# A change to a kernel

A Trainium2 kernel in Tile for eight cores. Each change is traced through the code before it is run; then its result is given, and at the end why.

## The inputs

From the reference program:

~~~python
kernel_name = 'mk_prb_d1_jaxref_r4_0041d0'
~~~

The reference program's inputs, by name, type and shape, before any split over the cores:

~~~text
L0_attn_x: bfloat16 [4, 2048, 256]
L0_attn_w_q: bfloat16 [256, 256]
L0_attn_w_k: bfloat16 [256, 256]
L0_attn_w_v: bfloat16 [256, 256]
L0_attn_w_o: bfloat16 [256, 256]
L0_ffn_weight: bfloat16 [256, 256]
L0_ffn_bias: bfloat16 [256]
L0_ffn_delta_w: bfloat16 [256, 8]
L0_ffn_delta_act: bfloat16 [1]
~~~

## The kernel

This version passes the check below.

~~~python
import math
import concourse.bass as bass
import concourse.tile as tile
from concourse import mybir
F32 = mybir.dt.float32
BF16 = mybir.dt.bfloat16
I16 = mybir.dt.int16
I32 = mybir.dt.int32
ALU = mybir.AluOpType
ACTF = mybir.ActivationFunctionType
AX = mybir.AxisListType
N_CORES = 8
HEADS, HD, D = 16, 16, 256
OWN = 1024
NKT = 16
NPAIR = 8
LN2 = math.log(2.0)
QSCALE = 0.25 * 128.0 / LN2
EXP_SCALE = LN2 / 128.0
MARGIN = 70.0
SHIFTS = (0, 43, 85)
def dve_unit(n):
    return False
def input_shard_spec():
    return {"L0_attn_x": (("core_a", "core_b"), None, None)}
def kernel(tc, ins, outs):
    nc = tc.nc
    out = outs[0]
    xf = ins["L0_attn_x"][:, :, :].flatten_outer_dims()
    pid = nc.sync.partition_id()
    cst = tc.alloc_tile_pool(name="cst", bufs=1)
    wrk = tc.alloc_tile_pool(name="wrk", bufs=3)
    pp = tc.alloc_tile_pool(name="pp", bufs=6)
    ps_s = tc.alloc_tile_pool(name="ps_s", bufs=3, space=bass.MemoryType.PSUM)
    ps_o = tc.alloc_tile_pool(name="ps_o", bufs=2, space=bass.MemoryType.PSUM)
    pools = [ps_o, ps_s, pp, wrk, cst]
    def misc_ps(shape, dtype=F32):
        return ps_o.tile(shape, dtype, tag="o", name="misc")
    x_sb = cst.tile([128, 16, D], BF16, name="x_sb")
    own0 = nc.sync.snap((pid % 2) * OWN)
    oth0 = nc.sync.snap(OWN - (pid % 2) * OWN)
    for g in range(4):
        base = own0 if g < 2 else oth0
        rows = xf[bass.ds(base + (g % 2) * 512, 512), :]
        nc.sync.dma_start(
            out=x_sb[:, g * 4 : g * 4 + 4, :],
            in_=rows.rearrange("(t p) d -> p t d", p=128),
        )
    wraw = {}
    for nm in ("w_k", "w_q", "w_v", "w_o"):
        t = cst.tile([128, 2, D], BF16, name=nm)
        nc.scalar.dma_start(out=t[:], in_=ins["L0_attn_" + nm][:, :].rearrange("(c p) i -> p c i", p=128))
        wraw[nm] = t
    wf_raw = cst.tile([128, 2, D], BF16, name="wf_raw")
    nc.gpsimd.dma_start(out=wf_raw[:], in_=ins["L0_ffn_weight"][:, :].rearrange("(c p) i -> p c i", p=128))
    dw = cst.tile([128, 2, 8], BF16, name="dw")
    nc.gpsimd.dma_start(out=dw[:], in_=ins["L0_ffn_delta_w"][:, :].rearrange("(c p) i -> p c i", p=128))
    bias_sb = cst.tile([1, D], BF16, name="bias_sb")
    nc.gpsimd.dma_start(out=bias_sb[:], in_=ins["L0_ffn_bias"][:].rearrange("(a i) -> a i", a=1))
    da = cst.tile([128, 1], BF16, name="da")
    nc.gpsimd.dma_start(out=da[:], in_=ins["L0_ffn_delta_act"][:].rearrange("(a i) -> a i", a=1).to_broadcast([128, 1]))
    ones_f = cst.tile([128, 128], F32, name="ones_f")
    nc.gpsimd.memset(ones_f[:], 1.0)
    id_f = cst.tile([128, 128], F32, name="id_f")
    nc.gpsimd.affine_select(out=id_f[:], in_=ones_f[:], compare_op=ALU.is_equal, fill=0.0, base=0,
                            pattern=[[-1, 128]], channel_multiplier=1)
    ident = cst.tile([128, 128], BF16, name="ident")
    nc.vector.tensor_copy(ident[:], id_f[:])
    eps_t = cst.tile([128, 1], F32, name="eps_t")
    nc.gpsimd.memset(eps_t[:], 1e-5)
    tiny_t = cst.tile([128, 1], F32, name="tiny_t")
    nc.gpsimd.memset(tiny_t[:], 1e-18)
    ones512 = cst.tile([128, 512], BF16, name="ones512")
    nc.gpsimd.memset(ones512[:], 1.0)
    e_k = cst.tile([128, 64], BF16, name="e_k")
    nc.gpsimd.memset(e_k[:], 0.0)
    nc.gpsimd.memset(e_k[0:1, 16:17], 1.0)
    nc.gpsimd.memset(e_k[0:1, 48:49], 1.0)
    sel = cst.tile([128, 2, 17], BF16, name="sel")
    for j in range(2):
        nc.vector.tensor_add(sel[:, j, :], ident[:, 32 * j : 32 * j + 17], ident[:, 64 + 32 * j : 64 + 32 * j + 17])
    v_sb = cst.tile([128, NKT, HEADS, 32], BF16, name="v_sb")
    nc.gpsimd.memset(v_sb[:], 1.0)
    wqt = cst.tile([128, 2, HEADS, 32], BF16, name="wqt")
    wkt = cst.tile([128, 2, HEADS, 32], BF16, name="wkt")
    nc.gpsimd.memset(wqt[:], 0.0)
    nc.gpsimd.memset(wkt[:], 0.0)
    cpl = cst.tile([128, 8, HEADS, 32], BF16, name="cpl")
    nc.gpsimd.memset(cpl[:], 0.0)
    xn_bf = cst.tile([128, 16, D], BF16, name="xn_bf")
    mv = cst.tile([128, 16, 2], F32, name="mv")
    rstd = cst.tile([128, 16], F32, name="rstd")
    nbias = cst.tile([128, 16], F32, name="nbias")
    xt = cst.tile([128, 2, 2048], BF16, name="xt")
    def layernorm(g):
        for t in range(4 * g, 4 * g + 4):
            st = wrk.tile([128, 6], F32, tag="bn", name="st")
            nc.vector.bn_stats(st[:], x_sb[:, t, :])
            nc.vector.bn_aggr(mv[:, t, :], st[:])
        sl = slice(4 * g, 4 * g + 4)
        lnv = wrk.tile([128, 4], F32, tag="lnv", name="lnv")
        nc.scalar.activation(lnv[:], mv[:, sl, 1], ACTF.Ln, bias=eps_t[:])
        nc.scalar.activation(rstd[:, sl], lnv[:], ACTF.Exp, scale=-0.5)
        nc.vector.scalar_tensor_tensor(nbias[:, sl], mv[:, sl, 0], -1.0, rstd[:, sl], op0=ALU.mult, op1=ALU.mult)
        for t in range(4 * g, 4 * g + 4):
            nc.vector.tensor_scalar(xn_bf[:, t, :], x_sb[:, t, :], rstd[:, t : t + 1], nbias[:, t : t + 1],
                                    op0=ALU.mult, op1=ALU.add)
        for fc in range(2):
            tp = misc_ps([128, 512], BF16)
            for i in range(4):
                nc.tensor.transpose(tp[:, i * 128 : (i + 1) * 128],
                                    xn_bf[:, 4 * g + i, fc * 128 : (fc + 1) * 128], ident[:])
            nc.vector.tensor_copy(xt[:, fc, g * 512 : (g + 1) * 512], tp[:])
    def transpose_w(src):
        tp = misc_ps([128, 2, D], BF16)
        for fc in range(2):
            for c in range(2):
                nc.tensor.transpose(tp[:, fc, c * 128 : (c + 1) * 128], src[:, c, fc * 128 : (fc + 1) * 128], ident[:])
        return tp
    def pad_heads(dst, tp):
        for fc in range(2):
            nc.vector.tensor_copy(dst[:, fc, :, 0:16], tp[:, fc, :].rearrange("p (h d) -> p h d", h=HEADS))
    pad_heads(wkt, transpose_w(wraw["w_k"]))
    pad_heads(wqt, transpose_w(wraw["w_q"]))
    def simple_t(nm):
        t = cst.tile([128, 2, D], BF16, name=nm + "t")
        nc.vector.tensor_copy(t[:], transpose_w(wraw[nm])[:])
        return t
    wqf = simple_t("w_q")
    wkf = simple_t("w_k")
    wvt = simple_t("w_v")
    for g in range(4):
        layernorm(g)
    k2 = cst.tile([128, HEADS, 16], F32, name="k2")
    q2 = cst.tile([128, 8, HEADS], F32, name="q2")
    def norms2(wt, t, dst):
        ps = misc_ps([128, D])
        for fc in range(2):
            nc.tensor.matmul(ps[:], lhsT=xt[:, fc, t * 128 : (t + 1) * 128], rhs=wt[:, fc, :], start=fc == 0, stop=fc == 1)
        sq = wrk.tile([128, D], F32, tag="sq", name="sq")
        nc.scalar.activation(sq[:], ps[:], ACTF.Square)
        nc.vector.tensor_reduce(dst, sq[:].rearrange("p (h d) -> p h d", h=HEADS), axis=AX.X, op=ALU.add)
    def shifts():
        kmx = cst.tile([128, HEADS], F32, name="kmx")
        nc.vector.tensor_reduce(kmx[:], k2[:], axis=AX.X, op=ALU.max)
        tp = misc_ps([16, 128])
        nc.tensor.transpose(tp[:], kmx[:], id_f[:])
        km1 = cst.tile([16, 1], F32, name="km1")
        nc.vector.tensor_reduce(km1[:], tp[:], axis=AX.X, op=ALU.max)
        kd = cst.tile([16, 16], F32, name="kd")
        nc.vector.tensor_scalar_mul(kd[:], id_f[0:16, 0:16], km1[:])
        kb = misc_ps([128, 16])
        nc.tensor.matmul(kb[:], lhsT=ones_f[0:16, :], rhs=kd[:], start=True, stop=True)
        lnk = cst.tile([128, HEADS], F32, name="lnk")
        nc.scalar.activation(lnk[:], kb[:], ACTF.Ln, bias=tiny_t[:])
        lnq = cst.tile([128, 8, HEADS], F32, name="lnq")
        nc.scalar.activation(lnq[:], q2[:], ACTF.Ln, bias=tiny_t[:])
        nc.vector.tensor_add(lnq[:], lnq[:], lnk[:].unsqueeze(1).to_broadcast([128, 8, HEADS]))
        nc.scalar.activation(lnq[:], lnq[:], ACTF.Exp, scale=0.5)
        nc.vector.tensor_scalar(cpl[:, :, :, 16], lnq[:], -1.0, 4.0 * MARGIN, op0=ALU.mult, op1=ALU.add)
    for t in range(16):
        norms2(wkf, t, k2[:, :, t])
        if t < 8:
            norms2(wqf, t, q2[:, t, :])
    shifts()
    qts, kts = [], []
    for p in range(NPAIR):
        qts.append(cst.tile([128, OWN], BF16, name=f"qt{p}"))
        kts.append(cst.tile([128, OWN], BF16, name=f"kt{p}"))
    xt_kt = xt[:].rearrange("p f (a b t) -> p f a b t", b=2, t=128)
    def proj_k(p, m, eng):
        ps = misc_ps([128, 512])
        for c in range(2):
            o = ps[64 * c : 64 * c + 64, :]
            for fc in range(2):
                nc.tensor.matmul(o, lhsT=wkt[:, fc, 2 * p : 2 * p + 2, :].rearrange("p h d -> p (h d)"),
                                 rhs=xt_kt[:, fc, 4 * m : 4 * m + 4, c, :], start=fc == 0, stop=False)
            nc.tensor.matmul(o, lhsT=e_k[:], rhs=ones512[:], start=False, stop=True)
        dst = kts[p][:, m * 512 : (m + 1) * 512]
        if eng == "act":
            nc.scalar.copy(dst, ps[:])
        else:
            nc.vector.tensor_copy(dst, ps[:])
    def proj_q(p, qb, eng):
        ps = misc_ps([128, 512])
        for c in range(2):
            o = ps[64 * c : 64 * c + 64, :]
            for fc in range(2):
                nc.tensor.matmul(o, lhsT=wqt[:, fc, 2 * p : 2 * p + 2, :].rearrange("p h d -> p (h d)"),
                                 rhs=xt[:, fc, qb * 512 : (qb + 1) * 512], start=fc == 0, stop=fc == 1)
                if fc == 1:
                    continue
                for t in range(4):
                    nc.tensor.matmul(o[:, t * 128 : (t + 1) * 128],
                                     lhsT=cpl[:, qb * 4 + t, 2 * p : 2 * p + 2, :].rearrange("p h d -> p (h d)"),
                                     rhs=ident[:], start=False, stop=False)
        dst = qts[p][:, qb * 512 : (qb + 1) * 512]
        if eng == "act":
            nc.scalar.mul(dst, ps[:], QSCALE)
        else:
            nc.vector.tensor_scalar_mul(dst, ps[:], QSCALE)
    def proj_v(k2, eng):
        ps = misc_ps([128, 2, D])
        for i in range(2):
            kt = 2 * k2 + i
            for fc in range(2):
                nc.tensor.matmul(ps[:, i, :], lhsT=xt[:, fc, kt * 128 : (kt + 1) * 128], rhs=wvt[:, fc, :],
                                 start=fc == 0, stop=fc == 1)
        src = ps[:].rearrange("p k (h d) -> p (k h) d", h=HEADS)
        dst = v_sb[:, 2 * k2 : 2 * k2 + 2, :, 0:16].rearrange("p k h d -> p (k h) d")
        if eng == "act":
            nc.scalar.copy(dst, src)
        else:
            nc.vector.tensor_copy(dst, src)
    proj_k(0, 0, "dve")
    proj_q(0, 0, "act")
    proj_k(0, 1, "act")
    for k in range(8):
        proj_v(k, "act" if k % 2 else "dve")
    wot = simple_t("w_o")
    def fp4_quant(xs, dst_q, n):
        mg = wrk.tile([128, n], I32, tag="mg", name="mg", bufs=2)
        nc.vector.tensor_single_scalar(mg[:], xs.bitcast(I32), 0x7F800000, op=ALU.bitwise_and)
        mgf = wrk.tile([128, n], F32, tag="mgf", name="mgf", bufs=2)
        nc.vector.tensor_scalar(mgf[:], mg[:].bitcast(F32), 1.0, 1.5 * 2.0**22, op0=ALU.max, op1=ALU.mult)
        nc.gpsimd.tensor_add(xs, xs, mgf[:])
        nc.gpsimd.tensor_sub(dst_q, xs, mgf[:])
    def block_scale(src3, nb, scale_out, inv_out, fac):
        am = wrk.tile([128, nb], F32, tag="am", name="am")
        nc.vector.tensor_reduce(am[:], src3, axis=AX.X, op=ALU.max, apply_absolute_value=True)
        nc.vector.tensor_scalar_max(am[:], am[:], 1e-30)
        ei = wrk.tile([128, nb], I32, tag="ei", name="ei")
        nc.vector.tensor_single_scalar(ei[:], am[:].bitcast(I32), 0x7F800000, op=ALU.bitwise_and)
        nc.vector.tensor_scalar_mul(scale_out, ei[:].bitcast(F32), 0.25)
        sf = wrk.tile([128, nb], F32, tag="sf", name="sf")
        if fac is None:
            nc.vector.tensor_copy(sf[:], scale_out)
        elif fac.shape[-1] == 1:
            nc.vector.tensor_scalar_mul(sf[:], scale_out, fac)
        else:
            nc.vector.tensor_mul(sf[:], scale_out, fac)
        nc.vector.reciprocal(inv_out, sf[:])
        return sf
    def exp2_tanh(dst, src, n):
        a = wrk.tile([128, n], F32, tag="et", name="et")
        nc.scalar.activation(a[:], src, ACTF.Exp, scale=8.0)
        nc.vector.tensor_scalar_add(a[:], a[:], 1.0)
        nc.vector.reciprocal(a[:], a[:])
        nc.vector.tensor_scalar(a[:], a[:], -LN2, 0.5 * LN2, op0=ALU.mult, op1=ALU.add)
        nc.scalar.activation(dst, a[:], ACTF.Exp)
    fac_a = cst.tile([128, 1], F32, name="fac_a")
    exp2_tanh(fac_a[:], da[:], 1)
    fac_w = cst.tile([128, 16], F32, name="fac_w")
    exp2_tanh(fac_w[:], dw[:].rearrange("p c b -> p (c b)"), 16)
    wfq = cst.tile([128, 2, D], BF16, name="wfq")
    wft = cst.tile([128, 2, D], BF16, name="wft")
    def ffn_weight():
        n = 2 * D
        w32 = wrk.tile([128, n], F32, tag="xs", name="w32", bufs=2)
        src3 = wf_raw[:].rearrange("p c (b k) -> p (c b) k", k=32)
        sc = wrk.tile([128, 16], F32, tag="sc", name="sc")
        inv = wrk.tile([128, 16], F32, tag="inv", name="inv")
        sf = block_scale(src3, 16, sc[:], inv[:], fac_w[:])
        w3 = w32[:].rearrange("p (b k) -> p b k", k=32)
        nc.vector.tensor_mul(w3, src3, inv[:].unsqueeze(2).to_broadcast([128, 16, 32]))
        nc.gpsimd.tensor_scalar(w32[:], w32[:], 6.0, -6.0, op0=ALU.min, op1=ALU.max)
        q = wrk.tile([128, n], F32, tag="q", name="q", bufs=2)
        fp4_quant(w32[:], q[:], n)
        nc.vector.tensor_scalar_mul(sf[:], sf[:], fac_a[:])
        nc.vector.tensor_mul(wfq[:].rearrange("p c (b k) -> p (c b) k", k=32), q[:].rearrange("p (b k) -> p b k", k=32),
                             sf[:].unsqueeze(2).to_broadcast([128, 16, 32]))
        nc.vector.tensor_copy(wft[:], transpose_w(wfq)[:])
    xq_t = cst.tile([128, 2, OWN], BF16, name="xq_t")
    def ffn_act(t2):
        n = 2 * D
        xs = wrk.tile([128, n], F32, tag="xs", name="xs", bufs=2)
        for i in range(2):
            t = 2 * t2 + i
            nc.gpsimd.tensor_scalar(xs[:, i * D : (i + 1) * D], x_sb[:, t, :], rstd[:, t : t + 1], nbias[:, t : t + 1],
                                    op0=ALU.mult, op1=ALU.add)
        x3 = xs[:].rearrange("p (b k) -> p b k", k=32)
        sc = wrk.tile([128, 16], F32, tag="sc", name="sc")
        inv = wrk.tile([128, 16], F32, tag="inv", name="inv")
        block_scale(x3, 16, sc[:], inv[:], fac_a[:])
        nc.gpsimd.tensor_mul(x3, x3, inv[:].unsqueeze(2).to_broadcast([128, 16, 32]))
        nc.gpsimd.tensor_scalar(xs[:], xs[:], 6.0, -6.0, op0=ALU.min, op1=ALU.max)
        q = wrk.tile([128, n], F32, tag="q", name="q", bufs=2)
        fp4_quant(xs[:], q[:], n)
        xq = wrk.tile([128, n], BF16, tag="xq", name="xq", bufs=2)
        nc.gpsimd.tensor_mul(xq[:].rearrange("p (b k) -> p b k", k=32), q[:].rearrange("p (b k) -> p b k", k=32),
                             sc[:].unsqueeze(2).to_broadcast([128, 16, 32]))
        tp = misc_ps([128, 2, D], BF16)
        for fc in range(2):
            for i in range(2):
                nc.tensor.transpose(tp[:, fc, i * 128 : (i + 1) * 128],
                                    xq[:, i * D + fc * 128 : i * D + (fc + 1) * 128], ident[:])
        nc.vector.tensor_copy(xq_t[:, :, t2 * D : (t2 + 1) * D], tp[:])
    units = [(qb, p, kt) for qb in range(2) for p in range(NPAIR) for kt in range(NKT)]
    s_tiles, p_tiles, o_tiles = {}, {}, {}
    recips = cst.tile([128, 16, 4, 2], F32, name="recips")
    lsum = cst.tile([128, 16, 4, 2], F32, name="lsum")
    attn = [cst.tile([128, 4, D], BF16, name=f"attn{qb}") for qb in range(2)]
    def emit_qk(n):
        qb, p, kt = units[n]
        c, i = kt % 2, kt // 2
        s = ps_s.tile([128, 2, 512], F32, tag="s", name="s")
        s_tiles[n] = s
        for j in range(2):
            r = slice(64 * c + 32 * j, 64 * c + 32 * j + 32)
            nc.tensor.matmul(s[:, j, :], lhsT=kts[p][r, i * 128 : (i + 1) * 128],
                             rhs=qts[p][r, qb * 512 : (qb + 1) * 512], start=True, stop=True)
    def emit_exp(n):
        s = s_tiles.pop(n)
        pt = pp.tile([128, 2, 512], BF16, tag="p", name="pt")
        nc.scalar.activation(pt[:], s[:], ACTF.Exp, scale=EXP_SCALE)
        p_tiles[n] = pt
    def emit_pv(n):
        qb, p, kt = units[n]
        c = kt % 2
        if kt == 0:
            o_tiles[(qb, p)] = ps_o.tile([128, 512], F32, tag="o", name="o_acc")
        o = o_tiles[(qb, p)]
        pt = p_tiles.pop(n)
        for j in range(2):
            r = slice(32 * (2 * c + j), 32 * (2 * c + j) + 32)
            nc.tensor.matmul(o[r, :], lhsT=v_sb[:, kt, 2 * p + j, :], rhs=pt[:, j, :],
                             start=kt < 2, stop=kt >= NKT - 2)
    def emit_norm(qb, p):
        o = o_tiles.pop((qb, p))
        osb = wrk.tile([128, 512], BF16, tag="osb", name="osb", bufs=2)
        nc.vector.tensor_copy(osb[:], o[:])
        nt = misc_ps([128, 4, 2, 17])
        for c in range(4):
            nc.tensor.matmul(nt[:, c, :, :].rearrange("p a b -> p (a b)"), lhsT=osb[:, c * 128 : (c + 1) * 128],
                             rhs=sel[:].rearrange("p a b -> p (a b)"), start=True, stop=True)
        rc = recips[:, qb * 8 + p, :, :]
        ls = lsum[:, qb * 8 + p, :, :]
        nc.vector.tensor_scalar_max(ls, nt[:, :, :, 16], 1e-36)
        nc.vector.reciprocal(rc, ls)
        nc.vector.tensor_mul(
            attn[qb][:, :, 2 * p * HD : (2 * p + 2) * HD].rearrange("p c (a b) -> p c a b", a=2),
            nt[:, :, :, 0:16], rc.unsqueeze(3).to_broadcast([128, 4, 2, 16]))
    every = [cst.tile([128, N_CORES, 4, D], BF16, name=f"every{qb}") for qb in range(2)]
    mine = [cst.tile([128, 4, D], BF16, name=f"mine{qb}") for qb in range(2)]
    out_v = out[:, :, :].flatten_outer_dims().rearrange("(r q c p) d -> q p r c d", r=N_CORES, q=2, c=4, p=128)
    def emit_out(qb):
        for c in range(4):
            tp = misc_ps([128, 2, 128], BF16)
            for fc in range(2):
                nc.tensor.transpose(tp[:, fc, :], attn[qb][:, c, fc * 128 : (fc + 1) * 128], ident[:])
            at = wrk.tile([128, 2, 128], BF16, tag="at", name="at")
            nc.vector.tensor_copy(at[:], tp[:])
            tok = slice((qb * 4 + c) * 128, (qb * 4 + c + 1) * 128)
            ps = misc_ps([128, D])
            for fc in range(2):
                nc.tensor.matmul(ps[:], lhsT=xq_t[:, fc, tok], rhs=wft[:, fc, :], start=fc == 0, stop=False)
            nc.tensor.matmul(ps[:], lhsT=ones512[0:1, 0:128], rhs=bias_sb[:], start=False, stop=False)
            for fc in range(2):
                nc.tensor.matmul(ps[:], lhsT=at[:, fc, :], rhs=wot[:, fc, :], start=False, stop=fc == 1)
            nc.vector.tensor_add(mine[qb][:, c, :], ps[:], x_sb[:, qb * 4 + c, :])
        with tc.collective(replica_groups=[list(range(N_CORES))], shared_outs=[every[qb][:]], sems=1) as cc:
            (recv,) = cc.sems
            inc = cc.remote_dma_broadcast_einops(
                every[qb][:].rearrange("p r c d -> p r (c d)"), mine[qb][:].rearrange("p c d -> p (c d)"),
                remote_sem=recv, repeat="R p f -> S p R f")
            cc.wait_inc(recv, inc, acquire=[every[qb][:]])
        for r in range(N_CORES):
            eng = (nc.sync, nc.scalar)[r % 2]
            eng.dma_start(out=out_v[qb][:, r, :, :], in_=every[qb][:, r, :, :])
    side = {}
    def at(qb, p, kt, fn):
        side.setdefault((qb, p, kt), []).append(fn)
    for p in range(1, NPAIR):
        at(0, p - 1, 3, lambda p=p: proj_k(p, 0, "dve"))
        at(0, p - 1, 5, lambda p=p: proj_k(p, 1, "dve"))
        at(0, p - 1, 7, lambda p=p: proj_q(p, 0, "dve"))
    for p in range(NPAIR):
        at(0, p, 9, lambda p=p: proj_q(p, 1, "dve"))
    at(0, 1, 11, ffn_weight)
    for t2 in range(4):
        at(0, 2 + t2, 11, lambda t2=t2: ffn_act(t2))
    LOOK = 3
    nu = len(units)
    for n in range(LOOK):
        emit_qk(n)
    for n in range(nu):
        emit_exp(n)
        if n + LOOK < nu:
            emit_qk(n + LOOK)
        emit_pv(n)
        qb, p, kt = units[n]
        for fn in side.pop((qb, p, kt), []):
            fn()
        if kt == NKT - 1:
            emit_norm(qb, p)
            if p == NPAIR - 1:
                emit_out(qb)
    for pl in pools:
        pl.release()
~~~

## The check

Each version is built for the chip and then run in the instruction-level simulator with its race detector on. The run must end, and the outputs must be finite and agree with the reference within bounds. A version can fail by a data race, a semaphore race, a deadlock, NaN or inf, wrong values, a read of memory that it has not written, or a refusal by the build. The simulator fills memory that was never written with NaN and refuses most reads of bytes that still belong to an earlier tile. Tile gives a tile its slot at its first write; tiles of one tag take their slots in the order in which the code first writes them, while other ready work may be reordered; a deadlock over slots is found when the kernel is built.

## Change 1, to the kernel above

~~~diff
--- before.py
+++ after.py
@@ -19,8 +19,10 @@
 EXP_SCALE = LN2 / 128.0
 MARGIN = 70.0
 SHIFTS = (0, 43, 85)
-def dve_unit(n):
-    return False
+Y_BIAS = 16045.7606
+D_KTS = (1, 4, 7, 10, 13)
+GROUPS5 = (((0, 2), 1), ((3, 5), 4), ((6, 8), 7), ((9, 11), 10), ((12, 14, 15), 13))
+GROUPS4 = (((0, 2, 12), 1), ((3, 5, 13), 4), ((6, 8, 14), 7), ((9, 11, 15), 10))
 def input_shard_spec():
     return {"L0_attn_x": (("core_a", "core_b"), None, None)}
 def kernel(tc, ins, outs):
@@ -30,12 +32,17 @@
     pid = nc.sync.partition_id()
     cst = tc.alloc_tile_pool(name="cst", bufs=1)
     wrk = tc.alloc_tile_pool(name="wrk", bufs=3)
-    pp = tc.alloc_tile_pool(name="pp", bufs=6)
-    ps_s = tc.alloc_tile_pool(name="ps_s", bufs=3, space=bass.MemoryType.PSUM)
-    ps_o = tc.alloc_tile_pool(name="ps_o", bufs=2, space=bass.MemoryType.PSUM)
-    pools = [ps_o, ps_s, pp, wrk, cst]
+    pp = tc.alloc_tile_pool(name="pp", bufs=7)
+    pd = tc.alloc_tile_pool(name="pd", bufs=3)
+    ps_a = tc.alloc_tile_pool(name="ps_a", bufs=2, space=bass.MemoryType.PSUM)
+    ps_d = tc.alloc_tile_pool(name="ps_d", bufs=3, space=bass.MemoryType.PSUM)
+    ps_o = tc.alloc_tile_pool(name="ps_o", bufs=1, space=bass.MemoryType.PSUM)
+    pools = [ps_o, ps_d, ps_a, pd, pp, wrk, cst]
+    nc.scalar.preload_act_table_set("natural_log_exp_and_others")
     def misc_ps(shape, dtype=F32):
-        return ps_o.tile(shape, dtype, tag="o", name="misc")
+        return ps_d.tile(shape, dtype, tag="d", name="misc")
+    def big_ps(shape):
+        return ps_a.tile(shape, F32, tag="a", name="big")
     x_sb = cst.tile([128, 16, D], BF16, name="x_sb")
     own0 = nc.sync.snap((pid % 2) * OWN)
     oth0 = nc.sync.snap(OWN - (pid % 2) * OWN)
@@ -87,7 +94,6 @@
     nc.gpsimd.memset(wkt[:], 0.0)
     cpl = cst.tile([128, 8, HEADS, 32], BF16, name="cpl")
     nc.gpsimd.memset(cpl[:], 0.0)
-    xn_bf = cst.tile([128, 16, D], BF16, name="xn_bf")
     mv = cst.tile([128, 16, 2], F32, name="mv")
     rstd = cst.tile([128, 16], F32, name="rstd")
     nbias = cst.tile([128, 16], F32, name="nbias")
@@ -102,15 +108,16 @@
         nc.scalar.activation(lnv[:], mv[:, sl, 1], ACTF.Ln, bias=eps_t[:])
         nc.scalar.activation(rstd[:, sl], lnv[:], ACTF.Exp, scale=-0.5)
         nc.vector.scalar_tensor_tensor(nbias[:, sl], mv[:, sl, 0], -1.0, rstd[:, sl], op0=ALU.mult, op1=ALU.mult)
+        xn_bf = wrk.tile([128, 4, D], BF16, tag="xn", name="xn_bf", bufs=2)
         for t in range(4 * g, 4 * g + 4):
-            nc.vector.tensor_scalar(xn_bf[:, t, :], x_sb[:, t, :], rstd[:, t : t + 1], nbias[:, t : t + 1],
+            nc.vector.tensor_scalar(xn_bf[:, t - 4 * g, :], x_sb[:, t, :], rstd[:, t : t + 1], nbias[:, t : t + 1],
                                     op0=ALU.mult, op1=ALU.add)
         for fc in range(2):
             tp = misc_ps([128, 512], BF16)
             for i in range(4):
                 nc.tensor.transpose(tp[:, i * 128 : (i + 1) * 128],
-                                    xn_bf[:, 4 * g + i, fc * 128 : (fc + 1) * 128], ident[:])
-            nc.vector.tensor_copy(xt[:, fc, g * 512 : (g + 1) * 512], tp[:])
+                                    xn_bf[:, i, fc * 128 : (fc + 1) * 128], ident[:])
+            nc.scalar.copy(xt[:, fc, g * 512 : (g + 1) * 512], tp[:])
     def transpose_w(src):
         tp = misc_ps([128, 2, D], BF16)
         for fc in range(2):
@@ -162,35 +169,34 @@
         norms2(wkf, t, k2[:, :, t])
         if t < 8:
             norms2(wqf, t, q2[:, t, :])
-    shifts()
     qts, kts = [], []
     for p in range(NPAIR):
         qts.append(cst.tile([128, OWN], BF16, name=f"qt{p}"))
         kts.append(cst.tile([128, OWN], BF16, name=f"kt{p}"))
     xt_kt = xt[:].rearrange("p f (a b t) -> p f a b t", b=2, t=128)
-    def proj_k(p, m, eng):
-        ps = misc_ps([128, 512])
-        for c in range(2):
-            o = ps[64 * c : 64 * c + 64, :]
+    def proj_k(p):
+        ps = big_ps([128, 2, 512])
+        for m in range(2):
             for fc in range(2):
-                nc.tensor.matmul(o, lhsT=wkt[:, fc, 2 * p : 2 * p + 2, :].rearrange("p h d -> p (h d)"),
-                                 rhs=xt_kt[:, fc, 4 * m : 4 * m + 4, c, :], start=fc == 0, stop=False)
-            nc.tensor.matmul(o, lhsT=e_k[:], rhs=ones512[:], start=False, stop=True)
-        dst = kts[p][:, m * 512 : (m + 1) * 512]
-        if eng == "act":
-            nc.scalar.copy(dst, ps[:])
-        else:
-            nc.vector.tensor_copy(dst, ps[:])
+                for c in range(2):
+                    nc.tensor.matmul(ps[64 * c : 64 * c + 64, m, :],
+                                     lhsT=wkt[:, fc, 2 * p : 2 * p + 2, :].rearrange("p h d -> p (h d)"),
+                                     rhs=xt_kt[:, fc, 4 * m : 4 * m + 4, c, :], start=fc == 0, stop=False)
+            for c in range(2):
+                nc.tensor.matmul(ps[64 * c : 64 * c + 64, m, :], lhsT=e_k[:], rhs=ones512[:], start=False, stop=True)
+        nc.scalar.copy(kts[p][:], ps[:].rearrange("p a b -> p (a b)"))
     def proj_q(p, qb, eng):
         ps = misc_ps([128, 512])
-        for c in range(2):
-            o = ps[64 * c : 64 * c + 64, :]
-            for fc in range(2):
+        for fc in range(2):
+            for c in range(2):
+                o = ps[64 * c : 64 * c + 64, :]
                 nc.tensor.matmul(o, lhsT=wqt[:, fc, 2 * p : 2 * p + 2, :].rearrange("p h d -> p (h d)"),
                                  rhs=xt[:, fc, qb * 512 : (qb + 1) * 512], start=fc == 0, stop=fc == 1)
-                if fc == 1:
-                    continue
-                for t in range(4):
+            if fc == 1:
+                continue
+            for t in range(4):
+                for c in range(2):
+                    o = ps[64 * c : 64 * c + 64, :]
                     nc.tensor.matmul(o[:, t * 128 : (t + 1) * 128],
                                      lhsT=cpl[:, qb * 4 + t, 2 * p : 2 * p + 2, :].rearrange("p h d -> p (h d)"),
                                      rhs=ident[:], start=False, stop=False)
@@ -199,32 +205,39 @@
             nc.scalar.mul(dst, ps[:], QSCALE)
         else:
             nc.vector.tensor_scalar_mul(dst, ps[:], QSCALE)
-    def proj_v(k2, eng):
-        ps = misc_ps([128, 2, D])
-        for i in range(2):
-            kt = 2 * k2 + i
+    def proj_v(k4):
+        ps = big_ps([128, 4, D])
+        for i in range(4):
+            kt = 4 * k4 + i
             for fc in range(2):
                 nc.tensor.matmul(ps[:, i, :], lhsT=xt[:, fc, kt * 128 : (kt + 1) * 128], rhs=wvt[:, fc, :],
                                  start=fc == 0, stop=fc == 1)
         src = ps[:].rearrange("p k (h d) -> p (k h) d", h=HEADS)
-        dst = v_sb[:, 2 * k2 : 2 * k2 + 2, :, 0:16].rearrange("p k h d -> p (k h) d")
-        if eng == "act":
-            nc.scalar.copy(dst, src)
-        else:
-            nc.vector.tensor_copy(dst, src)
-    proj_k(0, 0, "dve")
-    proj_q(0, 0, "act")
-    proj_k(0, 1, "act")
-    for k in range(8):
-        proj_v(k, "act" if k % 2 else "dve")
+        dst = v_sb[:, 4 * k4 : 4 * k4 + 4, :, 0:16].rearrange("p k h d -> p (k h) d")
+        nc.scalar.copy(dst, src)
+    v_x = cst.tile([128, len(D_KTS), 2, HEADS, 32], BF16, name="v_x")
+    def scaled_v(i):
+        for z in range(2):
+            nc.gpsimd.tensor_scalar(v_x[:, i, z, :, :], v_sb[:, D_KTS[i], :, :], 2.0 ** (-SHIFTS[z + 1] / 128.0), 0.0,
+                                    op0=ALU.mult, op1=ALU.add)
+    for k in range(4):
+        proj_v(k)
+    for i in range(len(D_KTS)):
+        scaled_v(i)
+    for p in range(NPAIR):
+        proj_k(p)
+    shifts()
+    proj_q(0, 0, "dve")
     wot = simple_t("w_o")
     def fp4_quant(xs, dst_q, n):
-        mg = wrk.tile([128, n], I32, tag="mg", name="mg", bufs=2)
+        mg = wrk.tile([128, n], I32, tag="mg", name="mg", bufs=1)
         nc.vector.tensor_single_scalar(mg[:], xs.bitcast(I32), 0x7F800000, op=ALU.bitwise_and)
-        mgf = wrk.tile([128, n], F32, tag="mgf", name="mgf", bufs=2)
+        mgf = wrk.tile([128, n], F32, tag="mgf", name="mgf", bufs=1)
         nc.vector.tensor_scalar(mgf[:], mg[:].bitcast(F32), 1.0, 1.5 * 2.0**22, op0=ALU.max, op1=ALU.mult)
         nc.gpsimd.tensor_add(xs, xs, mgf[:])
         nc.gpsimd.tensor_sub(dst_q, xs, mgf[:])
+        yield
+        yield
     def block_scale(src3, nb, scale_out, inv_out, fac):
         am = wrk.tile([128, nb], F32, tag="am", name="am")
         nc.vector.tensor_reduce(am[:], src3, axis=AX.X, op=ALU.max, apply_absolute_value=True)
@@ -261,15 +274,22 @@
         sc = wrk.tile([128, 16], F32, tag="sc", name="sc")
         inv = wrk.tile([128, 16], F32, tag="inv", name="inv")
         sf = block_scale(src3, 16, sc[:], inv[:], fac_w[:])
+        nc.vector.tensor_scalar_mul(sf[:], sf[:], fac_a[:])
         w3 = w32[:].rearrange("p (b k) -> p b k", k=32)
-        nc.vector.tensor_mul(w3, src3, inv[:].unsqueeze(2).to_broadcast([128, 16, 32]))
+        nc.gpsimd.tensor_mul(w3, src3, inv[:].unsqueeze(2).to_broadcast([128, 16, 32]))
         nc.gpsimd.tensor_scalar(w32[:], w32[:], 6.0, -6.0, op0=ALU.min, op1=ALU.max)
+        yield
+        yield
+        yield
         q = wrk.tile([128, n], F32, tag="q", name="q", bufs=2)
-        fp4_quant(w32[:], q[:], n)
-        nc.vector.tensor_scalar_mul(sf[:], sf[:], fac_a[:])
-        nc.vector.tensor_mul(wfq[:].rearrange("p c (b k) -> p (c b) k", k=32), q[:].rearrange("p (b k) -> p b k", k=32),
+        yield from fp4_quant(w32[:], q[:], n)
+        nc.gpsimd.tensor_mul(wfq[:].rearrange("p c (b k) -> p (c b) k", k=32), q[:].rearrange("p (b k) -> p b k", k=32),
                              sf[:].unsqueeze(2).to_broadcast([128, 16, 32]))
+        yield
+        yield
+        yield
         nc.vector.tensor_copy(wft[:], transpose_w(wfq)[:])
+        yield
     xq_t = cst.tile([128, 2, OWN], BF16, name="xq_t")
     def ffn_act(t2):
         n = 2 * D
@@ -278,57 +298,98 @@
             t = 2 * t2 + i
             nc.gpsimd.tensor_scalar(xs[:, i * D : (i + 1) * D], x_sb[:, t, :], rstd[:, t : t + 1], nbias[:, t : t + 1],
                                     op0=ALU.mult, op1=ALU.add)
+        yield
         x3 = xs[:].rearrange("p (b k) -> p b k", k=32)
         sc = wrk.tile([128, 16], F32, tag="sc", name="sc")
         inv = wrk.tile([128, 16], F32, tag="inv", name="inv")
         block_scale(x3, 16, sc[:], inv[:], fac_a[:])
         nc.gpsimd.tensor_mul(x3, x3, inv[:].unsqueeze(2).to_broadcast([128, 16, 32]))
         nc.gpsimd.tensor_scalar(xs[:], xs[:], 6.0, -6.0, op0=ALU.min, op1=ALU.max)
+        yield
+        yield
+        yield
         q = wrk.tile([128, n], F32, tag="q", name="q", bufs=2)
-        fp4_quant(xs[:], q[:], n)
+        yield from fp4_quant(xs[:], q[:], n)
         xq = wrk.tile([128, n], BF16, tag="xq", name="xq", bufs=2)
         nc.gpsimd.tensor_mul(xq[:].rearrange("p (b k) -> p b k", k=32), q[:].rearrange("p (b k) -> p b k", k=32),
                              sc[:].unsqueeze(2).to_broadcast([128, 16, 32]))
+        yield
+        yield
         tp = misc_ps([128, 2, D], BF16)
         for fc in range(2):
             for i in range(2):
                 nc.tensor.transpose(tp[:, fc, i * 128 : (i + 1) * 128],
                                     xq[:, i * D + fc * 128 : i * D + (fc + 1) * 128], ident[:])
         nc.vector.tensor_copy(xq_t[:, :, t2 * D : (t2 + 1) * D], tp[:])
-    units = [(qb, p, kt) for qb in range(2) for p in range(NPAIR) for kt in range(NKT)]
-    s_tiles, p_tiles, o_tiles = {}, {}, {}
+        yield
     recips = cst.tile([128, 16, 4, 2], F32, name="recips")
     lsum = cst.tile([128, 16, 4, 2], F32, name="lsum")
     attn = [cst.tile([128, 4, D], BF16, name=f"attn{qb}") for qb in range(2)]
-    def emit_qk(n):
-        qb, p, kt = units[n]
+    def qk(ps_ap, qb, p, kt, j):
         c, i = kt % 2, kt // 2
-        s = ps_s.tile([128, 2, 512], F32, tag="s", name="s")
-        s_tiles[n] = s
+        r = slice(64 * c + 32 * j, 64 * c + 32 * j + 32)
+        nc.tensor.matmul(ps_ap, lhsT=kts[p][r, i * 128 : (i + 1) * 128],
+                         rhs=qts[p][r, qb * 512 : (qb + 1) * 512], start=True, stop=True)
+    class Group:
+        def __init__(self, qb, p, akts, dkt, first, last):
+            self.qb, self.p, self.akts, self.dkt, self.first, self.last = qb, p, akts, dkt, first, last
+            self.pa, self.pd = [], None
+    groups = []
+    for b in range(16):
+        gl = GROUPS5 if b % 2 else GROUPS4
+        for gi, (ak, dk) in enumerate(gl):
+            groups.append(Group(b // NPAIR, b % NPAIR, ak, dk, gi == 0, gi == len(gl) - 1))
+    steps = [(g, a) for g in range(len(groups)) for a in range(len(groups[g].akts))]
+    a_ps, d_ps = {}, {}
+    o_tiles = {}
+    def emit_qk_a(s):
+        g, a = steps[s]
+        G = groups[g]
+        t = ps_a.tile([128, 2, 512], F32, tag="a", name="s_a")
+        a_ps[s] = t
         for j in range(2):
-            r = slice(64 * c + 32 * j, 64 * c + 32 * j + 32)
-            nc.tensor.matmul(s[:, j, :], lhsT=kts[p][r, i * 128 : (i + 1) * 128],
-                             rhs=qts[p][r, qb * 512 : (qb + 1) * 512], start=True, stop=True)
-    def emit_exp(n):
-        s = s_tiles.pop(n)
+            qk(t[:, j, :], G.qb, G.p, G.akts[a], j)
+        if a < 2:
+            t = ps_d.tile([128, 512], F32, tag="d", name="s_d")
+            d_ps[s] = t
+            qk(t[:], G.qb, G.p, G.dkt, a)
+    def emit_exp(s):
+        g, a = steps[s]
+        G = groups[g]
         pt = pp.tile([128, 2, 512], BF16, tag="p", name="pt")
-        nc.scalar.activation(pt[:], s[:], ACTF.Exp, scale=EXP_SCALE)
-        p_tiles[n] = pt
-    def emit_pv(n):
-        qb, p, kt = units[n]
-        c = kt % 2
-        if kt == 0:
-            o_tiles[(qb, p)] = ps_o.tile([128, 512], F32, tag="o", name="o_acc")
-        o = o_tiles[(qb, p)]
-        pt = p_tiles.pop(n)
-        for j in range(2):
-            r = slice(32 * (2 * c + j), 32 * (2 * c + j) + 32)
-            nc.tensor.matmul(o[r, :], lhsT=v_sb[:, kt, 2 * p + j, :], rhs=pt[:, j, :],
-                             start=kt < 2, stop=kt >= NKT - 2)
-    def emit_norm(qb, p):
+        nc.scalar.activation(pt[:], a_ps.pop(s)[:], ACTF.Exp, scale=EXP_SCALE)
+        G.pa.append(pt)
+        if a < 2:
+            if a == 0:
+                G.pd = [pd.tile([128, 2, 512], I16, tag=f"y{z}", name=f"y{z}") for z in range(3)]
+            y = G.pd
+            nc.vector.tensor_scalar(y[0][:, a, :], d_ps.pop(s)[:], Y_BIAS, 0.0, op0=ALU.add, op1=ALU.max)
+            if a == 1:
+                for z in (1, 2):
+                    nc.vector.tensor_single_scalar(y[z][:], y[0][:], SHIFTS[z], op=ALU.add)
+    def emit_pv(g):
+        G = groups[g]
+        if G.first:
+            o_tiles[(G.qb, G.p)] = ps_o.tile([128, 512], F32, tag="o", name="o_acc")
+        o = o_tiles[(G.qb, G.p)]
+        ops = [(v_sb[:, kt], pt[:]) for kt, pt in zip(G.akts, G.pa)]
+        d = D_KTS.index(G.dkt)
+        for z in range(3):
+            ops.append((v_sb[:, G.dkt] if z == 0 else v_x[:, d, z - 1], G.pd[z][:].bitcast(BF16)))
+        n = len(ops)
+        for k, (v, pt) in enumerate(ops):
+            c = k % 2
+            for j in range(2):
+                r = slice(32 * (2 * c + j), 32 * (2 * c + j) + 32)
+                nc.tensor.matmul(o[r, :], lhsT=v[:, 2 * G.p + j, :], rhs=pt[:, j, :],
+                                 start=G.first and k < 2, stop=G.last and k >= n - 2)
+        G.pa, G.pd = [], None
+    def norm_copy(qb, p):
         o = o_tiles.pop((qb, p))
         osb = wrk.tile([128, 512], BF16, tag="osb", name="osb", bufs=2)
         nc.vector.tensor_copy(osb[:], o[:])
+        return osb
+    def norm_rest(qb, p, osb):
         nt = misc_ps([128, 4, 2, 17])
         for c in range(4):
             nc.tensor.matmul(nt[:, c, :, :].rearrange("p a b -> p (a b)"), lhsT=osb[:, c * 128 : (c + 1) * 128],
@@ -343,21 +404,23 @@
     every = [cst.tile([128, N_CORES, 4, D], BF16, name=f"every{qb}") for qb in range(2)]
     mine = [cst.tile([128, 4, D], BF16, name=f"mine{qb}") for qb in range(2)]
     out_v = out[:, :, :].flatten_outer_dims().rearrange("(r q c p) d -> q p r c d", r=N_CORES, q=2, c=4, p=128)
-    def emit_out(qb):
-        for c in range(4):
-            tp = misc_ps([128, 2, 128], BF16)
-            for fc in range(2):
-                nc.tensor.transpose(tp[:, fc, :], attn[qb][:, c, fc * 128 : (fc + 1) * 128], ident[:])
-            at = wrk.tile([128, 2, 128], BF16, tag="at", name="at")
-            nc.vector.tensor_copy(at[:], tp[:])
-            tok = slice((qb * 4 + c) * 128, (qb * 4 + c + 1) * 128)
-            ps = misc_ps([128, D])
-            for fc in range(2):
-                nc.tensor.matmul(ps[:], lhsT=xq_t[:, fc, tok], rhs=wft[:, fc, :], start=fc == 0, stop=False)
-            nc.tensor.matmul(ps[:], lhsT=ones512[0:1, 0:128], rhs=bias_sb[:], start=False, stop=False)
-            for fc in range(2):
-                nc.tensor.matmul(ps[:], lhsT=at[:, fc, :], rhs=wot[:, fc, :], start=False, stop=fc == 1)
-            nc.vector.tensor_add(mine[qb][:, c, :], ps[:], x_sb[:, qb * 4 + c, :])
+    def out_tile(qb, c):
+        tp = misc_ps([128, 2, 128], BF16)
+        for fc in range(2):
+            nc.tensor.transpose(tp[:, fc, :], attn[qb][:, c, fc * 128 : (fc + 1) * 128], ident[:])
+        at = wrk.tile([128, 2, 128], BF16, tag="at", name="at")
+        nc.vector.tensor_copy(at[:], tp[:])
+        yield
+        tok = slice((qb * 4 + c) * 128, (qb * 4 + c + 1) * 128)
+        ps = misc_ps([128, D])
+        for fc in range(2):
+            nc.tensor.matmul(ps[:], lhsT=xq_t[:, fc, tok], rhs=wft[:, fc, :], start=fc == 0, stop=False)
+        nc.tensor.matmul(ps[:], lhsT=ones512[0:1, 0:128], rhs=bias_sb[:], start=False, stop=False)
+        for fc in range(2):
+            nc.tensor.matmul(ps[:], lhsT=at[:, fc, :], rhs=wot[:, fc, :], start=False, stop=fc == 1)
+        nc.vector.tensor_add(mine[qb][:, c, :], ps[:], x_sb[:, qb * 4 + c, :])
+        yield
+    def send(qb):
         with tc.collective(replica_groups=[list(range(N_CORES))], shared_outs=[every[qb][:]], sems=1) as cc:
             (recv,) = cc.sems
             inc = cc.remote_dma_broadcast_einops(
@@ -365,35 +428,54 @@
                 remote_sem=recv, repeat="R p f -> S p R f")
             cc.wait_inc(recv, inc, acquire=[every[qb][:]])
         for r in range(N_CORES):
-            eng = (nc.sync, nc.scalar)[r % 2]
-            eng.dma_start(out=out_v[qb][:, r, :, :], in_=every[qb][:, r, :, :])
-    side = {}
-    def at(qb, p, kt, fn):
-        side.setdefault((qb, p, kt), []).append(fn)
-    for p in range(1, NPAIR):
-        at(0, p - 1, 3, lambda p=p: proj_k(p, 0, "dve"))
-        at(0, p - 1, 5, lambda p=p: proj_k(p, 1, "dve"))
-        at(0, p - 1, 7, lambda p=p: proj_q(p, 0, "dve"))
-    for p in range(NPAIR):
-        at(0, p, 9, lambda p=p: proj_q(p, 1, "dve"))
-    at(0, 1, 11, ffn_weight)
-    for t2 in range(4):
-        at(0, 2 + t2, 11, lambda t2=t2: ffn_act(t2))
-    LOOK = 3
-    nu = len(units)
-    for n in range(LOOK):
-        emit_qk(n)
-    for n in range(nu):
-        emit_exp(n)
-        if n + LOOK < nu:
-            emit_qk(n + LOOK)
-        emit_pv(n)
-        qb, p, kt = units[n]
-        for fn in side.pop((qb, p, kt), []):
-            fn()
-        if kt == NKT - 1:
-            emit_norm(qb, p)
-            if p == NPAIR - 1:
-                emit_out(qb)
+            nc.sync.dma_start(out=out_v[qb][:, r, :, :], in_=every[qb][:, r, :, :])
+    cur = [0]
+    def side_work():
+        yield from ffn_weight()
+        for t2 in range(4):
+            yield from ffn_act(t2)
+        while cur[0] < NPAIR or not norm_done[0]:
+            yield
+        for c in range(4):
+            yield from out_tile(0, c)
+            yield
+        send(0)
+        while True:
+            yield
+    norm_done = [False]
+    side = side_work()
+    E = mybir.EngineType
+    ns = len(steps)
+    with tc.manual_schedule(engines={E.PE, E.Activation, E.DVE}):
+        emit_qk_a(0)
+        pending = None
+        for s in range(ns):
+            if s + 1 < ns:
+                emit_qk_a(s + 1)
+            emit_exp(s)
+            g, a = steps[s]
+            G = groups[g]
+            blk = G.qb * NPAIR + G.p
+            cur[0] = blk
+            if a == 1 and g > 0:
+                if pending is not None:
+                    norm_rest(*pending)
+                    norm_done[0] = blk >= NPAIR
+                    pending = None
+                emit_pv(g - 1)
+                P = groups[g - 1]
+                if P.last:
+                    pending = (P.qb, P.p, norm_copy(P.qb, P.p))
+            elif G.first and a == 0 and blk < 15:
+                proj_q((blk + 1) % NPAIR, (blk + 1) // NPAIR, "dve")
+            else:
+                next(side)
+        emit_pv(len(groups) - 1)
+        P = groups[-1]
+        norm_rest(P.qb, P.p, norm_copy(P.qb, P.p))
+        for c in range(4):
+            for _ in out_tile(1, c):
+                pass
+    send(1)
     for pl in pools:
         pl.release()
~~~

### Trace

1. The diff in order.
- Constants: `dve_unit` goes; `Y_BIAS`, `D_KTS`, `GROUPS5` and `GROUPS4` arrive.
- Pools: `pp` 7, `pd` 3, `ps_a` 2, `ps_d` 3, `ps_o` 1; an activation table preload; `misc_ps` moves to tag "d", and `big_ps` uses tag "a".
- `layernorm`: `xn_bf` becomes a rotating `wrk` tile, and the evacuation goes to ScalarE.
- `shifts()` moves after `proj_k`.
- `proj_k`, `proj_v`: two-bank PSUM tiles. `proj_q`: loops reordered.
- `v_x` and `scaled_v` are new.
- FFN functions become generators; `mg` and `mgf` have one buffer; some products move to GpSimd.
- Attention: groups, int16 exponentials `y0..y2`, a new `emit_pv`, and a split norm.
- `out_tile`, `send` and `side_work`, under `tc.manual_schedule` for PE, Activation and DVE; output DMAs all on `nc.sync`.

2. PSUM space. "a": `[128, 2, 512]` F32 is 4 KiB, two banks, times 2 = 4 banks. "d": one bank times 3. "o": one bank. The sum is 8 of 8, so it fits exactly.

3. SBUF space, bytes per partition, padded to 32.
- `cst` through `sel`: 8192+4096+1024+32+512+32+512+512+256+64+1024+128+96 = 16480.
- `v_sb` 16384, `wqt`/`wkt` 4096, `cpl` 8192, `mv`/`rstd`/`nbias` 256, `xt` 8192: 53600.
- Three transposed weights 3072, `k2`/`q2` 1536, tiles of `shifts` 736: 58944.
- `qts`+`kts` 32768, `v_x` 5·2·16·32·2 = 10240, `wot` 1024, factors 96, `wfq`/`wft` 2048, `xq_t` 4096: 109216.
- `recips`/`lsum` 1024, `attn` 4096, `every` 32768, `mine` 4096: 151200.
- `wrk`: bn+lnv 192, xn 4096, sq 3072, mg+mgf 4096, am/ei/sf/et 768, xs 4096, sc/inv 384, q 4096, xq 2048, osb 2048, at 1536 = 26432.
- `pp` 14336, `pd` 3 tags·3·2048 = 18432.

The total is 210400. The Trainium skill's SBUF page gives about 208 KiB usable, 212992, leaving 2592. It fits by these lines; any hidden constants would have to stay below that.

4. Do the groups cover every key tile once? `GROUPS5`: 0,2,3,5,6,8,9,11,12,14,15 plus 1,4,7,10,13 = 16. `GROUPS4`: 0,2,12,3,5,13,6,8,14,9,11,15 plus 1,4,7,10 = 16. Each `dkt` is in `D_KTS`, so `index` succeeds.

5. Accumulation bits in `emit_pv`. `start=G.first and k < 2`: k=0 takes quadrants 0,1 and k=1 takes 2,3, so every quadrant gets exactly one start. The Trainium skill's PSUM page makes the cleared region bank × written quadrants, so the starts do not disturb each other. With n=5 or 6, `k >= n - 2` covers both values of `c`. Parity no longer follows the key tile, but `sel` adds partitions 32j.. and 64+32j.., so either half may hold any key.

6. `proj_k`: each `m` is its own bank and each `c` its own quadrant pair; fc=0 starts, and `e_k` closes. `proj_v` puts two `i` groups in one bank, but i=0 is finished when i=1 starts. `proj_q`: both halves start at fc=0, `cpl` adds with start=False, and fc=1 closes. `cpl` is written by `shifts()` before the first `proj_q`. These are sound.

7. Row tiles in `qk`: j=0 and j=1 read different row groups. Could they write one bank? `t[:, j, :]` is 2 KiB per j, a separate bank, and each `s_d` is its own tile. No shared bank arises.

8. The int16 path. The scaled score is at most 70·128/ln2 = 12927; plus 16045.76 plus 85 gives about 29057, below the 32512 of bf16 infinity and within int16. `op1=ALU.max` with 0.0 removes negatives, so no sign bit appears. Is the scale right? 16256−16045.76 = 210.24, /128 = 1.6425, and 3·2^-1.6425 ≈ 0.961. Linear mantissas average about 4% high, so the three terms total about 1. `v_x` multiplies by 2^(-43/128) and 2^(-85/128), cancelling the shifts. It scales the ones columns too, so the denominators agree. Values and ones in `v_sb` are written before `scaled_v` reads them. GpSimd touches SBUF only. The path stays finite and close.

9. Slots under the fixed engine order. "a": `emit_qk_a(s + 1)` writes while tile s is unread, two live, and `emit_exp(s)` then frees s. "d": at most `s_d` for s and s+1, or s+1 plus one misc tile whose reader follows at once, since no PSUM tile is carried across a `yield`. Three suffice. "p": at a=1 of g, at most 3 of g−1 plus 2, so 5 of 7. `y0..y2`: two groups live of 3. "o": `norm_copy` directly follows the last `emit_pv` of a block, before the next first write. Program order itself is thus a feasible execution, and no cycle appears.

10. Query projections. At the first step of block blk, `proj_q((blk + 1) % NPAIR, (blk + 1) // NPAIR, "dve")`: block 0 writes pair 1, block 7 writes pair 0 of qb 1, block 14 writes pair 7. The first reader is `emit_qk_a(s + 1)` at the block's final step, later in program order. Block 0 itself has `proj_q(0, 0, "dve")`.

11. Side work count. `next(side)` runs 7 times in a 12-step block, 5 in an 11-step block, plus one extra in block 0: 49 in blocks 0–7. `ffn_weight` yields 3+2+3+1 = 9, each `ffn_act` 1+3+2+2+1 = 9, in total 45. So the FFN is emitted before block 8. Could `out_tile(0, c)` read `attn[0]` early? Block 7's `norm_copy` happens at a=1 of block 8's first group; `norm_rest` at a=1 of the second group sets `norm_done` with blk=8. Block 8's earlier calls spin in the `while`, as `norm_done` is still False. Then 4·3 = 12 calls and one for `send(0)` fit in the remaining roughly 48.

12. End of loop. Block 14's `pending` is consumed at block 15's second group. The tail runs `emit_pv` for the last group, its norm, all of `out_tile(1, c)`, then `send(1)`. Nothing is left unemitted.

13. Single-buffer `mg`/`mgf`. `mgf` is read by GpSimd `tensor_add` and `tensor_sub`; the next DVE write waits for readers already emitted. GpSimd waits only on earlier DVE work. `sf` in `ffn_weight` is multiplied by `fac_a` after `reciprocal(inv_out, sf[:])`, so the inverse is unaffected. Both callers use `yield from fp4_quant`, so its body runs.

14. `send(0)` sits inside `tc.manual_schedule`. How the collective's wait is placed there is not printed. Output DMAs moved off `nc.scalar`, so the printed lines put no DMA wait on the Activation queue, and no GpSimd compute follows `send(0)`.

15. Weighing. No fault follows from the printed lines. The residual risks are the 2592-byte SBUF margin (H) and the collective inside the manual region (D or H). The riskiest new access is the single "o" bank reused between blocks, closed by `nc.vector.tensor_copy(osb[:], o[:])` ahead of the next first `emit_pv`. The forecast is a pass.

Verdict before the run: it passes the check (chance of passing: 74 in 100).

### Result

The version passed the check.

## Why change 1 passed

A near version read memory that it had not written, or went out of bounds:

~~~text
concourse.bass_interp.WorkerFailure: Worker process crashed during simulation: 1 (exit code 1), 2 (exit code 1), 3 (exit code 1), 4 (exit code 1), 5 (exit code 1), 6 (exit code 1), 7 (exit code 1), 8 (exit code 1)
Worker 1 raised RuntimeError: Attempt to read data for sbuf tensor qt2_487 (id: 88) accessed memory that's uninitialized
(The other workers' errors are in this exception's `raised`, and on stderr.)
~~~

From that version to this one:

~~~diff
--- before.py
+++ after.py
@@ -430,19 +430,18 @@
         for r in range(N_CORES):
             nc.sync.dma_start(out=out_v[qb][:, r, :, :], in_=every[qb][:, r, :, :])
+    cur = [0]
     def side_work():
-        for b in range(1, 16):
-            if b >= 9 and b < 13:
-                yield from out_tile(0, b - 9)
-            if b == 13:
-                send(0)
-                yield
-            proj_q(b % NPAIR, b // NPAIR, "dve")
-            yield "block"
-            if b == 1:
-                yield from ffn_weight()
-            if 2 <= b < 6:
-                yield from ffn_act(b - 2)
+        yield from ffn_weight()
+        for t2 in range(4):
+            yield from ffn_act(t2)
+        while cur[0] < NPAIR or not norm_done[0]:
+            yield
+        for c in range(4):
+            yield from out_tile(0, c)
+            yield
+        send(0)
         while True:
-            yield "block"
+            yield
+    norm_done = [False]
     side = side_work()
     E = mybir.EngineType
@@ -451,5 +450,4 @@
         emit_qk_a(0)
         pending = None
-        blocked = False
         for s in range(ns):
             if s + 1 < ns:
@@ -458,9 +456,10 @@
             g, a = steps[s]
             G = groups[g]
-            if G.first and a == 0:
-                blocked = False
+            blk = G.qb * NPAIR + G.p
+            cur[0] = blk
             if a == 1 and g > 0:
                 if pending is not None:
                     norm_rest(*pending)
+                    norm_done[0] = blk >= NPAIR
                     pending = None
                 emit_pv(g - 1)
@@ -468,6 +467,8 @@
                 if P.last:
                     pending = (P.qb, P.p, norm_copy(P.qb, P.p))
-            elif not blocked and pending is None:
-                blocked = next(side) == "block"
+            elif G.first and a == 0 and blk < 15:
+                proj_q((blk + 1) % NPAIR, (blk + 1) // NPAIR, "dve")
+            else:
+                next(side)
         emit_pv(len(groups) - 1)
         P = groups[-1]
~~~

The place most easily broken is the order of query projections against their first read. Code order decides whether `qts[p]` is filled before `qk` reads it. `emit_qk_a(s + 1)` reads the next block's queries at the current block's last step. Here `elif G.first and a == 0 and blk < 15:` runs `proj_q((blk + 1) % NPAIR, (blk + 1) // NPAIR, "dve")` at each block's first step, independent of the FFN generators.

In the near version the projections sat in `side_work`, behind the FFN yields. The first call emits pair 1 and blocks. Block 1 then makes five calls: one at its first step, none while `pending` is set, three at later `a == 0` steps and one at the last group's `a == 2`. After `b == 1`, `ffn_weight` yields nine times, so pair 2's `proj_q` needs the tenth call after that first one, inside block 2. Its queries are read at block 1's last step. The message names `qt2_487` as uninitialized, matching `qt2`. The rule is the check's refusal of unwritten memory; the ordering comes from the code.

On a chip. No chip run of this version is shown, and a pass in the simulator leaves that open.

The trace in hindsight. The forecast was right. Step 10 decided it, closing every `qts` read. Step 8 is false in "32512 of bf16 infinity": 255·128 = 32640, and 29057 stays below it. Step 13 is false in "GpSimd waits only on earlier DVE work": `rstd` comes from `nc.scalar.activation`, and the third `xq` tile waits for a slot until PE transposes have read the first; no cycle follows. Step 14 left a doubt open: `cc.wait_inc` by default executes nothing, and this core's later accesses to the `acquire=` buffer, here the output DMAs, wait. The result settles its doubt and the 2592-byte margin of step 3. Step 15 ranked the "o" bank as riskiest; the near run shows the query order broke instead.

To carry over. When projections move into a generator stepped by a hand-ordered schedule, count the calls each block really makes against the yields standing before each producer. Include the read that prefetches the next block at the current block's last step.
